# A change to a kernel

A Trainium2 kernel in Tile for eight cores. Each change is traced through the code before it is run; then its result is given, and at the end why.

## The inputs

From the reference program:

~~~python
kernel_name = 'mk_xattn_ffn_d1_seqx_r8_694b48'
~~~

The reference program's inputs, by name, type and shape, before any split over the cores:

~~~text
x: bfloat16 [8, 256, 128]
ctx_2048: bfloat16 [8, 512, 256]
L0_xattn_w_qkv: bfloat16 [384, 128]
L0_xattn_w_proj: bfloat16 [128, 128]
L0_xattn_b_proj: bfloat16 [128]
L0_ffn_conf_w: bfloat16 [8, 128]
L0_ffn_conf_b: bfloat16 [8]
L0_ffn_gate_w: bfloat16 [8, 512, 128]
L0_ffn_up_w: bfloat16 [8, 512, 128]
L0_ffn_down_w: bfloat16 [8, 128, 512]
L0_ffn_wealth: bfloat16 [8]
~~~

## The kernel

This version passes the check below. Lines that stand in the diff are not repeated here, as marked.

~~~python
from concourse import bass, mybir
from concourse.masks import make_identity
F32 = mybir.dt.float32
BF = mybir.dt.bfloat16
ACT = mybir.ActivationFunctionType
ALU = mybir.AluOpType
AX = mybir.AxisListType
ENG = mybir.EngineType
SAFE = 60.0
GROUPS = [list(range(8))]
def input_shard_spec():
    d = ("core_a", "core_b", "hbm")
    return {
        "x": (d, None, None),
        "ctx_2048": (d, None, None),
        "L0_ffn_gate_w": (d, None, None),
        "L0_ffn_up_w": (d, None, None),
        "L0_ffn_down_w": (d, None, None),
    }
def kernel(tc, ins, outs):
    nc = tc.nc
    out = outs[0]
    x, ctx = ins["x"], ins["ctx_2048"]
    NI = 2
    with (
# ... lines 26 to 34 stand in the diff
        nc.sync.dma_start(out=x_sb[:, 0, :], in_=x[0, 0:128, :])
        nc.sync.dma_start(out=wq_sb[:], in_=ins["L0_xattn_w_qkv"][:, :].rearrange("(t p) c -> p t c", p=128))
        nc.sync.dma_start(out=ctx_sb[:], in_=ctx[0].rearrange("(t p) c -> p t c", p=128))
        nc.sync.dma_start(out=x_sb[:, 1, :], in_=x[0, 128:256, :])
        gw_sb = cp.tile([128, 4, 128], BF, name="gw_sb")
        uw_sb = cp.tile([128, 4, 128], BF, name="uw_sb")
        dw_sb = cp.tile([128, 512], BF, name="dw_sb")
        nc.sync.dma_start(out=gw_sb[:], in_=ins["L0_ffn_gate_w"][0].rearrange("(t p) c -> p t c", p=128))
        nc.sync.dma_start(out=uw_sb[:], in_=ins["L0_ffn_up_w"][0].rearrange("(t p) c -> p t c", p=128))
        nc.sync.dma_start(out=dw_sb[:], in_=ins["L0_ffn_down_w"][0])
        wp_sb = cp.tile([128, 128], BF, name="wp_sb")
        nc.sync.dma_start(out=wp_sb[:], in_=ins["L0_xattn_w_proj"][:, :])
        cw_sb = cp.tile([8, 128], BF, name="cw_sb")
        nc.sync.dma_start(out=cw_sb[:], in_=ins["L0_ffn_conf_w"][:, :])
        bp_sb = cp.tile([128, 128], BF, name="bp_sb")
        nc.sync.dma_start(out=bp_sb[:], in_=ins["L0_xattn_b_proj"][:].partition_broadcast(128))
        cb_sb = cp.tile([1, 8], BF, name="cb_sb")
        nc.sync.dma_start(out=cb_sb[:], in_=ins["L0_ffn_conf_b"][:].unsqueeze(0))
        we_sb = cp.tile([128, 8], BF, name="we_sb")
        nc.sync.dma_start(out=we_sb[:], in_=ins["L0_ffn_wealth"][:].partition_broadcast(128))
        with tc.manual_schedule(engines={ENG.PE, ENG.Activation, ENG.DVE, ENG.Pool}):
            ident = cp.tile([128, 128], BF, name="ident")
            msk = cp.tile([128, 16], BF, name="msk")
            warm = cp.tile([128, 512], BF, name="warm")
            epst = cp.tile([128, 1], F32, name="epst")
            ones1 = cp.tile([1, 128], BF, name="ones1")
            hwe = cp.tile([128, 8], F32, name="hwe")
            neghalf = cp.tile([128, 1], F32, name="neghalf")
            vx = cp.tile([128, 6, 16, 9], BF, name="vx")
            iota8 = cp.tile([128, 8], F32, name="iota8")
            okt = cp.tile([16, 2], BF, name="okt")
            aT_fb = cp.tile([128, 256], BF, name="aT_fb")
            nc.vector.memset(warm[:], 0.0)
            nc.vector.memset(epst[:], 1e-5)
            wqm = cp.tile([128, 544], BF, name="wqm")
            nc.vector.memset(wqm[:], 0.0)
            qfull = cp.tile([128, 2, 16, 128], BF, name="qfull")
            nc.vector.memset(qfull[:, 0], 0.0)
            make_identity(nc, ident[:])
            nc.gpsimd.memset(msk[:], 1.0)
            nc.gpsimd.affine_select(out=msk[:], in_=msk[:], pattern=[[-8, 16]], base=0, channel_multiplier=1, compare_op=ALU.is_ge, fill=0.0)
            nc.gpsimd.affine_select(out=msk[:], in_=msk[:], pattern=[[8, 16]], base=7, channel_multiplier=-1, compare_op=ALU.is_ge, fill=0.0)
            nc.gpsimd.memset(neghalf[:], -0.5)
            nc.gpsimd.memset(ones1[:], 1.0)
            ones8 = cp.tile([128, 8], F32, name="ones8")
            nc.gpsimd.memset(ones8[:], 1.0)
            nc.gpsimd.memset(vx[:, :, :, 8:9], 1.0)
            nc.gpsimd.iota(iota8[:], pattern=[[1, 8]], base=0, channel_multiplier=0, allow_small_or_imprecise_dtypes=True)
            def ln_first(src):
                st = wp.tile([128, 6], F32, name="st")
                nc.vector.bn_stats(out=st[:], in_=src)
                return st
            def ln_second(st, act=False):
                mv = wp.tile([128, 2], F32, name="mv")
                rs = wp.tile([128, 1], F32, name="rs")
                nc.vector.bn_aggr(out=mv[:], in_=st[:])
                if act:
                    nc.scalar.activation(out=rs[:], in_=mv[:, 1:2], func=ACT.Sqrt, bias=epst[:])
                    nc.vector.reciprocal(out=rs[:], in_=rs[:])
                else:
                    nc.gpsimd.tensor_tensor(out=mv[:, 1:2], in0=mv[:, 1:2], in1=epst[:], op=ALU.add)
                    nc.gpsimd.tensor_tensor(out=rs[:], in0=mv[:, 1:2], in1=neghalf[:], op=ALU.pow)
                return mv, rs
            def ln_apply(src, dst, mv, rs):
                nc.vector.tensor_scalar(out=dst, in0=src, scalar1=mv[:, 0:1], scalar2=rs[:], op0=ALU.subtract, op1=ALU.mult)
            xn = cp.tile([128, 2, 128], BF, name="xn")
            wqT = cp.tile([128, 3, 128], BF, name="wqT")
            kT = cp.tile([128, 768], BF, name="kT")
            xnT = cp.tile([128, 256], BF, name="xnT")
# ... lines 104 to 114 stand in the diff
                for j in range(4):
                    nc.tensor.matmul(ps(j), wqm[:, j * 128:(j + 1) * 128], xnT[:, t * 128:(t + 1) * 128], start=True, stop=True)
                fills()
            def q_spread(t):
                for hq in range(4):
                    r = slice(hq * 32, hq * 32 + 32)
                    nc.vector.tensor_copy(out=qfull[r, t, hq * 4:hq * 4 + 4, :], in_=qblk[r, t])
# ... lines 122 to 129 stand in the diff
            nc.vector.tensor_copy(
                out=wqm[:].rearrange("p (j x) -> p j x", x=136)[:, :, 0:128].rearrange("p j (a b) -> p j a b", b=32)[:, :, :, 0:8],
                in_=ps[:, 0, :].rearrange("p (a j d) -> p j a d", j=4, d=8))
            st1 = ln_first(x_sb[:, 1, :])
            xn_transpose(0)
            for t in range(4):
                nc.tensor.transpose(psk[:, t, :], ctx_sb[:, t, 0:128], ident[:])
# ... lines 137 to 143 stand in the diff
            q_block(0, lambda j: psq[j // 2][:, (j % 2) * 128:(j % 2) * 128 + 128], q_fill0)
            ln_apply(x_sb[:, 1, :], xn[:, 1, :], mv1, rs1)
            q_spread(0)
            nc.gpsimd.memset(okt[:, 1:2], 1.0)
            nc.gpsimd.memset(qfull[:, 1], 0.0)
            nc.gpsimd.memset(aT_fb[:], 0.0)
            nc.gpsimd.tensor_copy(out=vx[:, 0:4, :, 0:8], in_=ctx_sb[:, :, 128:256].rearrange("p t (h d) -> p t h d", d=8))
            SC = 8 ** -0.5
            x1 = cp.tile([128, 2, 128], F32, name="x1")
            x2 = cp.tile([128, 2, 128], BF, name="x2")
            x2T = cp.tile([128, 256], BF, name="x2T")
            JOIN = (5, 6, 7)
            x2w = cp.tile([128, len(JOIN), 128], BF, name="x2w")
            x2wT = cp.tile([128, len(JOIN), 128], BF, name="x2wT")
            comb = cp.tile([128, 2, 8], F32, name="comb")
            xb = cp.tile([128, 2, 128], F32, name="xb")
            ob = cp.tile([128, 2, 128], BF, name="ob")
            wT = [cp.tile([128, 4, 128], BF, name=f"wT{j}") for j in range(3)]
            wall = [cp.tile([128, 8, 4, 128], BF, name=f"wall{j}") for j in range(3)]
            wpT = cp.tile([128, 128], BF, name="wpT")
            cwT = cp.tile([128, 8], BF, name="cwT")
# ... lines 165 to 171 stand in the diff
                        r = slice(hq * 32, hq * 32 + 32)
                        nc.tensor.matmul(sp[:, b, :], kT[r, kt * 128:(kt + 1) * 128], qblk[r, t, :, :].rearrange("p a b -> p (a b)"), start=True, stop=True)
                    else:
                        nc.tensor.matmul(sp[:, b, :], kT[:, kt * 128:(kt + 1) * 128],
                                         qfull[:, t, hq * 4:hq * 4 + 4, :].rearrange("p a b -> p (a b)"), start=True, stop=True)
            def s_exp(g):
                sp = sps.pop(g)
                pes[g] = pe = pp.tile([128, 2, 4, 128], BF, name="pe", tag="pe")
                nc.scalar.activation(out=pe[:].rearrange("p a b c -> p a (b c)"), in_=sp[:], func=ACT.Exp, scale=SC)
            def pv_unit(o, pe, j):
                for b in range(2):
                    u = 2 * j + b
                    kt, hq = u // 4, u % 4
                    for hh in range(4):
                        h = hq * 4 + hh
                        nc.tensor.matmul(o[:, h, :], pe[:, b, hh, :], vx[:, kt, h, :],
                                         start=(u == 0 and hh == 0), stop=(kt == 5), skip_group_check=True)
# ... lines 189 to 210 stand in the diff
                if j < 2:
                    nc.vector.tensor_copy(out=wT[j][:], in_=ps[:])
                else:
                    nc.vector.tensor_scalar(out=wT[j][:], in0=ps[:], scalar1=0.5, scalar2=None, op0=ALU.mult)
            def wgather():
                with tc.collective(replica_groups=GROUPS, shared_outs=[w[:] for w in wall], sems=3) as cc:
                    for j in range(3):
                        cc.remote_dma_broadcast_einops(
                            wall[j][:].rearrange("p r a b -> p r (a b)"), wT[j][:].rearrange("p a b -> p (a b)"), remote_sem=cc.sems[j], repeat="R p f -> S p R f")
# ... lines 220 to 226 stand in the diff
                nc.vector.tensor_copy(out=cwT[:], in_=ps[:, 1, 0:8])
                nc.gpsimd.tensor_scalar(out=hwe[:], in0=we_sb[:], scalar1=0.5, scalar2=None, op0=ALU.mult)
                for t in range(2):
                    nc.gpsimd.tensor_tensor(out=xb[:, t, :], in0=x_sb[:, t, :], in1=bp_sb[:], op=ALU.add)
            def chain(t, o):
                S = {}
                def d0():
                    rd = wp.tile([128, 16], F32, name="rd")
                    nc.vector.reciprocal(out=rd[:], in_=o[:, :, 8])
# ... lines 236 to 247 stand in the diff
                def p2b1():
                    S["st"] = ln_first(x1[:, t, :])
                def p2b2():
                    S["mv"], S["rs"] = ln_second(S["st"])
                def p2b():
                    p2b1()
                    p2b2()
# ... lines 255 to 265 stand in the diff
                    S["z"] = z = wp.tile([128, 8], F32, name="z")
                    nc.scalar.activation(out=z[:], in_=S["lg"][:], func=ACT.Tanh, scale=0.5)
                def p6a():
                    z = S["z"]
                    nc.vector.scalar_tensor_tensor(out=z[:], in0=z[:], scalar=1.0, in1=hwe[:], op0=ALU.add, op1=ALU.mult)
                    S["m8"] = m8 = wp.tile([128, 8], F32, name="m8")
                    nc.vector.max(out=m8[:], in_=z[:])
                def p6m():
                    z, m8 = S["z"], S["m8"]
                    S["mid"] = mid = wp.tile([128, 1], F32, name="mid")
                    nc.vector.tensor_scalar(out=mid[:], in0=m8[:, 0:1], scalar1=m8[:, 1:2], scalar2=-0.5, op0=ALU.add, op1=ALU.mult)
                def p6i():
                    z, m8 = S["z"], S["m8"]
                    S["i8"] = i8 = wp.tile([128, 8], mybir.dt.uint32, name="i8")
                    nc.vector.max_index(i8[:], m8[:], z[:])
                def p6b():
                    hot = wp.tile([128, 2, 8], F32, name="hot")
                    nc.vector.tensor_tensor(
                        out=hot[:], in0=iota8[:].unsqueeze(1).to_broadcast([128, 2, 8]),
                        in1=S["i8"][:, 0:2].unsqueeze(2).to_broadcast([128, 2, 8]), op=ALU.is_equal)
                    S["top"] = top = wp.tile([128, 8], F32, name="top")
                    nc.vector.tensor_tensor(out=top[:], in0=hot[:, 0, :], in1=hot[:, 1, :], op=ALU.add)
                def p6h():
                    S["hot"] = hot = wp.tile([128, 2, 8], F32, name="hot")
                    nc.vector.tensor_tensor(
                        out=hot[:], in0=iota8[:].unsqueeze(1).to_broadcast([128, 2, 8]),
                        in1=S["i8"][:, 0:2].unsqueeze(2).to_broadcast([128, 2, 8]), op=ALU.is_equal)
                def p7p():
                    hot, th = S["hot"], S["th"]
                    top = wp.tile([128, 8], F32, name="top")
                    nc.gpsimd.tensor_tensor(out=th[:], in0=th[:], in1=ones8[:], op=ALU.add)
                    nc.gpsimd.tensor_tensor(out=top[:], in0=hot[:, 0, :], in1=hot[:, 1, :], op=ALU.add)
                    nc.gpsimd.tensor_tensor(out=comb[:, t, :], in0=th[:], in1=top[:], op=ALU.mult)
                def x2_weigh():
# ... lines 300 to 352 stand in the diff
                hh = F[u]["hh"]
                for c in range(4):
                    h = hh[c // 2][:, c % 2, :] if isinstance(hh, list) else hh[:, c, :]
                    nc.tensor.matmul(dn[:], h, wall[2][:, e, c, :], start=(c == 0 and not (join and e != JOIN[0])), stop=(c == 3 and not (join and e != JOIN[-1])))
            def f_acc(u):
                t, e = u
                dn = F.pop(u)["dn"]
                if t == 0 or e not in JOIN:
                    sc = wp.tile([128, 128], F32, name="sc")
                    nc.scalar.activation(out=sc[:], in_=dn[:], func=ACT.Copy, scale=comb[:, t, e:e + 1])
# ... lines 363 to 384 stand in the diff
                with tc.collective(replica_groups=GROUPS, shared_outs=[every[:, t]], sems=1) as cc:
                    cc.remote_dma_broadcast_einops(every[:, t], ob[:, t, :], remote_sem=cc.sems[0], repeat="R p f -> S p R f")
                    cc.wait_inc(cc.sems[0], 16, acquire=[every[:, t]])
                nc.sync.dma_start(out=out[:, t * 128:(t + 1) * 128, :].rearrange("b p c -> p b c"), in_=every[:, t])
            sq = cp.tile([128, 1024], BF, name="sq")
            nmax = cp.tile([16, 4], F32, name="nmax")
            flag = cp.tile([1, 1], mybir.dt.int32, name="flag")
            af = cp.tile([128, 2, 16, 8], BF, name="af")
            def sq_ctx():
                nc.vector.tensor_tensor(out=sq[:, 0:512], in0=kT[:, 0:512], in1=kT[:, 0:512], op=ALU.mult)
            def sq_self():
# ... lines 396 to 413 stand in the diff
            def true_max_attention():
                for t in range(2):
                    with tc.For_i(0, 16) as h:
# ... lines 417 to 423 stand in the diff
                        nm = wp.tile([128, 1], F32, name="nm")
                        nc.vector.tensor_reduce(out=nm[:], in_=sf[:, 0:768], axis=AX.X, op=ALU.max)
# ... lines 426 to 432 stand in the diff
                        nc.vector.tensor_copy(out=pT[:], in_=pt[:])
                        of = sf[:, 768:777]
                        for kt in range(6):
                            nc.tensor.matmul(of, pT[:, kt, :], vx[:, kt, bass.ds(h, 1), :].rearrange("p a b -> p (a b)"), start=(kt == 0), stop=(kt == 5))
# ... lines 437 to 443 stand in the diff
                nc.vector.memset(qfull[:], 0.0)
                nc.vector.memset(vx[:, :, :, 0:8], 0.0)
                for pe in pes.values():
                    nc.vector.memset(pe[:], 1.0)
                for o in O.values():
                    nc.vector.memset(o[:], 0.0)
                for sp in sps.values():
                    nc.vector.memset(sp[:], 0.0)
            def do_if():
                fv = nc.values_load(flag[0:1, 0:1], min_val=0, max_val=1, skip_runtime_bounds_check_because="only whether it is zero is used")
                with tc.If(fv, preferred_fallthrough_block=False):
                    true_max_attention()
            O = {}
# ... lines 457 to 463 stand in the diff
                def f():
                    if t not in C:
                        C[t] = chain(t, O[t])
                    C[t][n]()
                return f
            def fn(f, *a):
                return lambda: f(*a)
            us = [(0, e) for e in range(8)]
            items = {
                0: [],
                1: [self_kq],
                2: [fn(wtrans, 1), self_v],
                3: [fn(wtrans, 2), wgather, sq_ctx],
                4: [sq_self, norm_ctx],
                5: [norm_self, fn(pv, 0), fn(pv, 1)],
                6: [fn(pv, 2), fn(pv, 3), norm_count, norm_flag],
                7: [fn(pv, 4)],
                8: [do_if, self_q1, fn(q_spread, 1), fn(pv, 5)],
                9: [fn(pv, 6), fn(pv, 7)],
                10: [fn(pv, 8), fn(pv, 9)],
                11: [small_trans, fn(pv, 10)],
                12: [fn(pv, 11), ch(0, "d0")],
                13: [ch(0, "p1"), fn(pv, 12)],
                14: [ch(0, "p2a"), ch(0, "p2b"), fn(pv, 13)],
                15: [ch(0, "p2c"), fn(pv, 14)],
                16: [fn(pv, 15)],
                17: [ch(0, "p3"), fn(pv, 16)],
                18: [fn(f_gu_, us[0]), ch(0, "p4"), fn(pv, 17)],
                19: [fn(f_silu, us[0], True), ch(0, "p5"), fn(f_mul, us[0], True), ch(0, "p6a"), ch(0, "p6m"), ch(0, "p6i"), ch(0, "p6b"), fn(pv, 18)],
                20: [fn(pv, 19), fn(f_gu_, us[1])],
                21: [fn(pv, 20)],
                22: [fn(f_silu, us[1], True), ch(0, "p7a"), ch(0, "p7b"), fn(f_mul, us[1], True), fn(f_down, us[0]), fn(pv, 21)],
                23: [fn(pv, 22), fn(f_gu_, us[2]), fn(pv, 23)],
            }
            s_mm(0)
            s_mm(1)
            wtrans(0)
            self_x()
            for g in range(24):
                s_exp(g)
                if g + 2 < 24:
                    s_mm(g + 2)
                for f in items[g]:
                    f()
            units = [(0, e) for e in range(NI, 8)] + [(1, e) for e in range(8)]
            n = len(units)
# ... lines 510 to 525 stand in the diff
            def hook(h):
                for c in h.get(k, ()):
                    ch(1, c)()
            for k in range(n + 1):
                hook(act)
                if k + 1 < n - 1:
                    f_silu(units[k + 1])
                elif k + 1 == n - 1:
                    f_last_silu(units[k + 1])
                if k == 0:
                    f_acc(us[1])
                if k >= LAG:
# ... lines 538 to 543 stand in the diff
                    f_last_mul(units[k])
                hook(dve)
                if k >= 1:
                    f_down(units[k - 1])
                hook(pe)
                if 1 <= k < LAG - 1:
# ... lines 550 to 559 stand in the diff
~~~

## The check

Each version is built for the chip and then run in the instruction-level simulator with its race detector on. The run must end, and the outputs must be finite and agree with the reference within bounds. A version can fail by a data race, a semaphore race, a deadlock, NaN or inf, wrong values, a read of memory that it has not written, or a refusal by the build. The simulator fills memory that was never written with NaN and refuses most reads of bytes that still belong to an earlier tile. Tile gives a tile its slot at its first write; tiles of one tag take their slots in the order in which the code first writes them, while other ready work may be reordered; a deadlock over slots is found when the kernel is built.

## Change 1, to the kernel above

~~~diff
--- before.py
+++ after.py
@@ -26,9 +26,19 @@
         tc.sbuf_pool(name="const", bufs=1) as cp,
         tc.sbuf_pool(name="work", bufs=3) as wp,
         tc.sbuf_pool(name="pexp", bufs=9) as pp,
-        tc.psum_pool(name="psS", bufs=3) as psS,
-        tc.psum_pool(name="psA", bufs=2) as psA,
+        tc.psum_pool(name="ps", bufs=1) as psp,
     ):
+        BANK = 2048
+        late = []
+        def s_tile(shape, dt, name):
+            return psp.tile(shape, dt, name=name, tag="s", bufs=3, offset=0)
+        def bank_tile(b, shape, dt, name):
+            return psp.tile(shape, dt, name=name, tag=f"b{b}", bufs=1, offset=b * BANK)
+        def a_tile(shape, dt, name):
+            if not late:
+                return psp.tile(shape, dt, name=name, tag="a", bufs=2, offset=6 * BANK)
+            late[0] += 1
+            return bank_tile((3, 6, 7)[late[0] % 3], shape, dt, name)
         x_sb = cp.tile([128, 2, 128], BF, name="x_sb")
         wq_sb = cp.tile([128, 3, 128], BF, name="wq_sb")
         ctx_sb = cp.tile([128, 4, 256], BF, name="ctx_sb")
@@ -104,11 +114,11 @@
             qT = cp.tile([128, 256], BF, name="qT")
             qblk = cp.tile([128, 2, 4, 128], BF, name="qblk")
             def warm_up(n):
-                ps = psS.tile([128, 2, 512], F32, name="wps", tag="s")
+                ps = s_tile([128, 2, 512], F32, "wps")
                 for i in range(n):
                     nc.tensor.matmul(ps[:, 0, :], warm[:, 0:128], warm[:], start=True, stop=True)
             def xn_transpose(t):
-                ps = psA.tile([128, 128], BF, name="pst", tag="a")
+                ps = a_tile([128, 128], BF, "pst")
                 nc.tensor.transpose(ps[:], xn[:, t, :], ident[:])
                 nc.vector.tensor_copy(out=xnT[:, t * 128:(t + 1) * 128], in_=ps[:])
             def q_block(t, ps, fills):
@@ -122,8 +132,8 @@
             warm_up(6)
             mv0, rs0 = ln_second(ln_first(x_sb[:, 0, :]), True)
             nc.scalar.preload_act_table_set("exp_and_others")
-            ps = psS.tile([128, 3, 128], BF, name="pst", tag="s")
-            psk = psS.tile([128, 4, 128], BF, name="pst", tag="s")
+            ps = s_tile([128, 3, 128], BF, "pst")
+            psk = s_tile([128, 4, 128], BF, "pst")
             for t in range(3):
                 nc.tensor.transpose(ps[:, t, :], wq_sb[:, t, :], ident[:])
             ln_apply(x_sb[:, 0, :], xn[:, 0, :], mv0, rs0)
@@ -137,7 +147,7 @@
             nc.scalar.copy(out=kT[:, 0:512], in_=psk[:].rearrange("p a b -> p (a b)"))
             mv1, rs1 = ln_second(st1)
             nc.vector.tensor_copy(out=wqT[:], in_=ps[:])
-            psq = [psA.tile([128, 512], F32, name="psq", tag="a") for _ in range(2)]
+            psq = [a_tile([128, 512], F32, "psq") for _ in range(2)]
             def q_fill0():
                 for b, e in ((0, nc.vector.tensor_copy), (1, nc.scalar.copy)):
                     e(out=qblk[:, 0, 2 * b:2 * b + 2, :], in_=psq[b][:, 0:256].rearrange("p (j c) -> p j c", c=128))
@@ -165,7 +175,7 @@
             sps, pes = {}, {}
             def s_mm(g):
                 t, j = divmod(g, 12)
-                sps[g] = sp = psS.tile([128, 2, 512], F32, name="sp", tag="s")
+                sps[g] = sp = s_tile([128, 2, 512], F32, "sp")
                 for b in range(2):
                     kt, hq = divmod(2 * j + b, 4)
                     if g < 2:
@@ -189,22 +199,22 @@
             def self_x():
                 xn_transpose(1)
             def self_kq():
-                qk = psA.tile([128, 2, 256], F32, name="qk", tag="a")
+                qk = a_tile([128, 2, 256], F32, "qk")
                 nc.tensor.matmul(qk[:, 0, :], wqT[:, 1, :], xnT[:], start=True, stop=True)
                 nc.tensor.matmul(qk[:, 1, :], wqT[:, 0, :], xnT[:], start=True, stop=True)
                 nc.vector.tensor_copy(out=kT[:, 512:768], in_=qk[:, 0, :])
                 nc.vector.tensor_copy(out=qT[:], in_=qk[:, 1, :])
             def self_q1():
-                psq = psA.tile([128, 4, 128], F32, name="psq", tag="a")
+                psq = a_tile([128, 4, 128], F32, "psq")
                 q_block(1, lambda j: psq[:, j, :], lambda: nc.vector.tensor_copy(out=qblk[:, 1], in_=psq[:]))
             def self_v():
-                vs = psA.tile([128, 2, 128], F32, name="vs", tag="a")
+                vs = a_tile([128, 2, 128], F32, "vs")
                 for t in range(2):
                     nc.tensor.matmul(vs[:, t, :], xnT[:, t * 128:(t + 1) * 128], wqT[:, 2, :], start=True, stop=True)
                 nc.vector.tensor_copy(out=vx[:, 4:6, :, 0:8], in_=vs[:].rearrange("p t (h d) -> p t h d", d=8))
             def wtrans(j):
                 srcw = (gw_sb, uw_sb, dw_sb)[j]
-                ps = psA.tile([128, 4, 128], BF, name="pst", tag="a")
+                ps = a_tile([128, 4, 128], BF, "pst")
                 for t in range(4):
                     s = srcw[:, t, :] if j < 2 else srcw[:, t * 128:(t + 1) * 128]
                     nc.tensor.transpose(ps[:, t, :], s, ident[:])
@@ -220,7 +230,7 @@
                     for j in range(3):
                         cc.wait_inc(cc.sems[j], 16, acquire=[wall[j][:]])
             def small_trans():
-                ps = psA.tile([128, 2, 128], BF, name="pst", tag="a")
+                ps = a_tile([128, 2, 128], BF, "pst")
                 nc.tensor.transpose(ps[:, 0, :], wp_sb[:], ident[:])
                 nc.tensor.transpose(ps[:, 1, 0:8], cw_sb[:], ident[0:8, 0:8])
                 nc.vector.tensor_copy(out=wpT[:], in_=ps[:, 0, :])
@@ -236,12 +246,12 @@
                     S["a"] = a = wp.tile([128, 16, 8], BF, name="a")
                     nc.vector.tensor_tensor(out=a[:], in0=o[:, :, 0:8], in1=rd[:].unsqueeze(2).to_broadcast([128, 16, 8]), op=ALU.mult)
                 def p1():
-                    ps = psA.tile([128, 128], BF, name="pst", tag="a")
+                    ps = a_tile([128, 128], BF, "pst")
                     nc.tensor.transpose(ps[:], S["a"][:].rearrange("p h d -> p (h d)"), ident[:])
                     S["aT"] = aT = wp.tile([128, 128], BF, name="aT")
                     nc.vector.tensor_copy(out=aT[:], in_=ps[:])
                 def p2a():
-                    pj = psA.tile([128, 128], F32, name="pj", tag="a")
+                    pj = a_tile([128, 128], F32, "pj")
                     nc.tensor.matmul(pj[:], aT_fb[:, t * 128:(t + 1) * 128], wpT[:], start=True, stop=False)
                     nc.tensor.matmul(pj[:], S["aT"][:], wpT[:], start=False, stop=True)
                     nc.vector.tensor_tensor(out=x1[:, t, :], in0=pj[:], in1=xb[:, t, :], op=ALU.add)
@@ -255,11 +265,11 @@
                 def p2c():
                     ln_apply(x1[:, t, :], x2[:, t, :], S["mv"], S["rs"])
                 def p3():
-                    ps = psA.tile([128, 128], BF, name="pst", tag="a")
+                    ps = a_tile([128, 128], BF, "pst")
                     nc.tensor.transpose(ps[:], x2[:, t, :], ident[:])
                     nc.vector.tensor_copy(out=x2T[:, t * 128:(t + 1) * 128], in_=ps[:])
                 def p4():
-                    S["lg"] = lg = psA.tile([128, 8], F32, name="lg", tag="a")
+                    S["lg"] = lg = a_tile([128, 8], F32, "lg")
                     nc.tensor.matmul(lg[:], ones1[:], cb_sb[:], start=True, stop=False)
                     nc.tensor.matmul(lg[:], x2T[:, t * 128:(t + 1) * 128], cwT[:], start=False, stop=True)
                 def p5():
@@ -300,53 +310,66 @@
                     for i, e in enumerate(JOIN):
                         nc.vector.tensor_scalar(out=x2w[:, i, :], in0=x2[:, t, :], scalar1=comb[:, t, e:e + 1], scalar2=None, op0=ALU.mult)
                 def x2_turn():
-                    ps = psA.tile([128, 4, 128], BF, name="pst", tag="a")
+                    ps = a_tile([128, 4, 128], BF, "pst")
                     for i in range(len(JOIN)):
                         nc.tensor.transpose(ps[:, i, :], x2w[:, i, :], ident[:])
-                    nc.vector.tensor_copy(out=x2wT[:], in_=ps[:, 0:len(JOIN), :])
+                    S["xw"] = ps
+                def x2_back():
+                    nc.vector.tensor_copy(out=x2wT[:], in_=S["xw"][:, 0:len(JOIN), :])
                 def p7a():
                     S["th"] = th = wp.tile([128, 8], F32, name="th8")
                     nc.scalar.activation(out=th[:], in_=S["z"][:], func=ACT.Tanh, bias=S["mid"][:])
                 def p7b():
                     nc.vector.scalar_tensor_tensor(out=comb[:, t, :], in0=S["th"][:], scalar=1.0, in1=S["top"][:], op0=ALU.add, op1=ALU.mult)
-                return dict(d0=d0, p1=p1, p2a=p2a, p2b=p2b, p2b1=p2b1, p2b2=p2b2, p2c=p2c, p3=p3, p4=p4, p5=p5, p6a=p6a, p6m=p6m, p6i=p6i, p6h=p6h, p7p=p7p, x2_weigh=x2_weigh, x2_turn=x2_turn, p6b=p6b, p7a=p7a, p7b=p7b)
+                return dict(d0=d0, p1=p1, p2a=p2a, p2b=p2b, p2b1=p2b1, p2b2=p2b2, p2c=p2c, p3=p3, p4=p4, p5=p5, p6a=p6a, p6m=p6m, p6i=p6i, p6h=p6h, p7p=p7p, x2_weigh=x2_weigh, x2_turn=x2_turn, x2_back=x2_back, p6b=p6b, p7a=p7a, p7b=p7b)
             def tokens(t, e, half):
                 if half == 1 and t == 1 and e in JOIN:
                     return x2wT[:, JOIN.index(e), :]
                 return x2T[:, t * 128:(t + 1) * 128]
             def f_gu(t, e):
-                gu = psS.tile([128, 2, 4, 128], F32, name="gu", tag="s")
+                gu = s_tile([128, 2, 4, 128], F32, "gu")
                 for half in range(2):
                     for c in range(4):
                         nc.tensor.matmul(gu[:, half, c, :], wall[half][:, e, c, :], tokens(t, e, half), start=True, stop=True)
                 return gu
             F = {}
             def f_gu_(u):
-                F[u] = {"gu": f_gu(*u)}
+                t, e = u
+                gu = f_gu(t, e)
+                F[u] = {"ga": gu[:, 0], "up": gu[:, 1]}
+            GATE, UP = (0, 4), (1, 5, 2)
+            def f_gu1(i):
+                t, e = u = units[i]
+                ga = bank_tile(GATE[(i - 1) % 2], [128, 4, 128], F32, "ga")
+                up = bank_tile(UP[(i - 1) % 3], [128, 4, 128], F32, "up")
+                for half, ps in enumerate((ga, up)):
+                    for c in range(4):
+                        nc.tensor.matmul(ps[:, c, :], wall[half][:, e, c, :], tokens(t, e, half), start=True, stop=True)
+                F[u] = {"ga": ga[:], "up": up[:]}
             def f_silu(u, tanh=False):
                 F[u]["sil"] = sil = wp.tile([128, 4, 128], BF, name="sil")
                 if tanh:
-                    nc.scalar.activation(out=sil[:], in_=F[u]["gu"][:, 0], func=ACT.Tanh, scale=0.5)
+                    nc.scalar.activation(out=sil[:], in_=F[u]["ga"], func=ACT.Tanh, scale=0.5)
                 else:
-                    nc.scalar.activation(out=sil[:], in_=F[u]["gu"][:, 0], func=ACT.Silu)
+                    nc.scalar.activation(out=sil[:], in_=F[u]["ga"], func=ACT.Silu)
             def f_mul(u, tanh=False, part=(0, 1)):
-                gu, sil = F[u]["gu"], F[u]["sil"]
+                ga, up, sil = F[u]["ga"], F[u]["up"], F[u]["sil"]
                 if tanh and 0 in part:
                     F[u]["th"] = th = wp.tile([128, 4, 128], BF, name="th")
-                    nc.vector.scalar_tensor_tensor(out=th[:], in0=sil[:], scalar=1.0, in1=gu[:, 0], op0=ALU.add, op1=ALU.mult)
+                    nc.vector.scalar_tensor_tensor(out=th[:], in0=sil[:], scalar=1.0, in1=ga, op0=ALU.add, op1=ALU.mult)
                 if tanh and 1 in part:
                     F[u]["hh"] = hh = wp.tile([128, 4, 128], BF, name="hh")
-                    nc.vector.scalar_tensor_tensor(out=hh[:], in0=gu[:, 1], scalar=0.5, in1=F[u]["th"][:], op0=ALU.mult, op1=ALU.mult)
+                    nc.vector.scalar_tensor_tensor(out=hh[:], in0=up, scalar=0.5, in1=F[u]["th"][:], op0=ALU.mult, op1=ALU.mult)
                 if not tanh:
                     F[u]["hh"] = hh = wp.tile([128, 4, 128], BF, name="hh")
-                    nc.vector.tensor_tensor(out=hh[:], in0=gu[:, 1], in1=sil[:], op=ALU.mult)
+                    nc.vector.tensor_tensor(out=hh[:], in0=up, in1=sil[:], op=ALU.mult)
             def f_down(u):
                 t, e = u
                 join = t == 1 and e in JOIN
                 if join and e != JOIN[0]:
                     dn = F["join"]
                 else:
-                    dn = psA.tile([128, 128], F32, name="dn", tag="a")
+                    dn = a_tile([128, 128], F32, "dn")
                 if join:
                     F["join"] = dn
                 F[u]["dn"] = dn
@@ -363,22 +386,17 @@
                     nc.gpsimd.tensor_tensor(out=(x1 if e < 7 else ob)[:, t, :], in0=sc[:], in1=x1[:, t, :], op=ALU.add)
                 elif e == JOIN[-1]:
                     nc.vector.tensor_tensor(out=ob[:, t, :], in0=dn[:], in1=x1[:, t, :], op=ALU.add)
-            def f_last_gu(u):
-                t, e = u
-                ga = psS.tile([128, 4, 128], F32, name="ga", tag="s")
-                up = psS.tile([128, 4, 128], F32, name="up", tag="s")
-                sil = wp.tile([128, 4, 128], BF, name="sil")
-                for half, ps in enumerate((ga, up)):
-                    for c in range(4):
-                        nc.tensor.matmul(ps[:, c, :], wall[half][:, e, c, :], tokens(t, e, half), start=True, stop=True)
-                F[u] = {"ga": ga, "up": up, "sil": sil}
             def f_last_silu(u):
-                nc.scalar.activation(out=F[u]["sil"][:], in_=F[u]["ga"][:], func=ACT.Silu)
+                F[u]["sil"] = []
+                for c in (0, 2):
+                    sil = wp.tile([128, 2, 128], BF, name=f"sil{c}")
+                    nc.scalar.activation(out=sil[:], in_=F[u]["ga"][:, c:c + 2], func=ACT.Silu)
+                    F[u]["sil"].append(sil)
             def f_last_mul(u):
                 F[u]["hh"] = []
                 for c in (0, 2):
                     hh = wp.tile([128, 2, 128], BF, name=f"hh{c}")
-                    nc.vector.tensor_tensor(out=hh[:], in0=F[u]["up"][:, c:c + 2], in1=F[u]["sil"][:, c:c + 2], op=ALU.mult)
+                    nc.vector.tensor_tensor(out=hh[:], in0=F[u]["up"][:, c:c + 2], in1=F[u]["sil"][c // 2][:], op=ALU.mult)
                     F[u]["hh"].append(hh)
             every = cp.tile([128, 2, 8, 128], BF, name="every")
             def send(t):
@@ -396,18 +414,18 @@
                 nc.vector.tensor_tensor(out=sq[:, 512:768], in0=kT[:, 512:768], in1=kT[:, 512:768], op=ALU.mult)
                 nc.vector.tensor_tensor(out=sq[:, 768:1024], in0=qT[:], in1=qT[:], op=ALU.mult)
             def norm_ctx():
-                pn = psA.tile([16, 512], F32, name="pn", tag="a")
+                pn = a_tile([16, 512], F32, "pn")
                 nc.tensor.matmul(pn[:], msk[:], sq[:, 0:512], start=True, stop=True)
                 nc.vector.tensor_reduce(out=nmax[:, 0:1], in_=pn[:], axis=AX.X, op=ALU.max)
             def norm_self():
-                pn = psA.tile([16, 2, 256], F32, name="pn", tag="a")
+                pn = a_tile([16, 2, 256], F32, "pn")
                 nc.tensor.matmul(pn[:].rearrange("p a b -> p (a b)"), msk[:], sq[:, 512:1024], start=True, stop=True)
                 nc.vector.tensor_reduce(out=nmax[:, 1:3], in_=pn[:], axis=AX.X, op=ALU.max)
                 nc.vector.scalar_tensor_tensor(out=nmax[:, 3:4], in0=nmax[:, 0:1], scalar=nmax[:, 1:2], in1=nmax[:, 2:3], op0=ALU.max, op1=ALU.mult)
                 nc.vector.tensor_scalar(out=okt[:, 0:1], in0=nmax[:, 3:4], scalar1=8.0 * SAFE * SAFE, scalar2=None, op0=ALU.is_le)
             pfs = {}
             def norm_count():
-                pfs[0] = pf = psA.tile([1, 1], F32, name="pf", tag="a")
+                pfs[0] = pf = a_tile([1, 1], F32, "pf")
                 nc.tensor.matmul(pf[:], okt[:, 0:1], okt[:, 1:2], start=True, stop=True)
             def norm_flag():
                 nc.vector.tensor_scalar(out=flag[:], in0=pfs[0][:], scalar1=15.5, scalar2=None, op0=ALU.is_lt)
@@ -417,7 +435,7 @@
                         ql_t = wp.tile([128, 128], BF, name="ql")
                         nc.vector.tensor_tensor(out=ql_t[:], in0=qT[:, t * 128:(t + 1) * 128], in1=msk[:, bass.ds(h, 1)].to_broadcast([128, 128]), op=ALU.mult)
                         ql = ql_t[:]
-                        sp = psS.tile([128, 2, 512], F32, name="sp", tag="s")
+                        sp = s_tile([128, 2, 512], F32, "sp")
                         sf = sp[:].rearrange("p a b -> p (a b)")
                         nc.tensor.matmul(sf[:, 0:512], ql, kT[:, 0:512], start=True, stop=True)
                         nc.tensor.matmul(sf[:, 512:768], ql, kT[:, 512:768], start=True, stop=True)
@@ -426,7 +444,7 @@
                         nc.vector.tensor_scalar(out=nm[:], in0=nm[:], scalar1=-SC, scalar2=None, op0=ALU.mult)
                         pq = wp.tile([128, 768], BF, name="pq")
                         nc.scalar.activation(out=pq[:], in_=sf[:, 0:768], func=ACT.Exp, scale=SC, bias=nm[:])
-                        pt = psA.tile([128, 6, 128], BF, name="pt", tag="a")
+                        pt = a_tile([128, 6, 128], BF, "pt")
                         for kt in range(6):
                             nc.tensor.transpose(pt[:, kt, :], pq[:, kt * 128:(kt + 1) * 128], ident[:])
                         pT = wp.tile([128, 6, 128], BF, name="pT")
@@ -437,7 +455,7 @@
                         rf = wp.tile([128, 1], F32, name="rf")
                         nc.vector.reciprocal(out=rf[:], in_=of[:, 8:9])
                         nc.vector.tensor_scalar(out=af[:, t, bass.ds(h, 1), :].rearrange("p a b -> p (a b)"), in0=of[:, 0:8], scalar1=rf[:], scalar2=None, op0=ALU.mult)
-                    pt = psA.tile([128, 128], BF, name="pt", tag="a")
+                    pt = a_tile([128, 128], BF, "pt")
                     nc.tensor.transpose(pt[:], af[:, t].rearrange("p h d -> p (h d)"), ident[:])
                     nc.vector.tensor_copy(out=aT_fb[:, t * 128:(t + 1) * 128], in_=pt[:])
                 nc.vector.memset(kT[:], 0.0)
@@ -457,7 +475,7 @@
             def pv(g):
                 t, j = divmod(g, 12)
                 if j == 0:
-                    O[t] = psA.tile([128, 16, 9], F32, name="o", tag="a")
+                    O[t] = a_tile([128, 16, 9], F32, "o")
                 pv_unit(O[t], pes.pop(g), j)
             C = {}
             def ch(t, n):
@@ -510,16 +528,18 @@
             f_silu(units[0], True)
             f_acc(us[0])
             ch(1, "d0")()
-            f_gu_(units[1])
+            f_gu1(1)
             f_mul(units[0], True, (0,))
             f_down(us[1])
             ch(1, "p1")()
-            f_gu_(units[2])
+            f_gu1(2)
             f_mul(units[0], True, (1,))
             ch(1, "p2a")()
+            late.append(-1)
             act = {6: ["p7a", "p7p"]}
             act_late = {4: ["p5", "p6a", "p6m"]}
-            dve = {1: ["p2b"], 3: ["p2c"], 5: ["p6i", "p6h"], 7: ["x2_weigh"]}
+            dve_early = {3: ["p2c"]}
+            dve = {1: ["p2b"], 5: ["p6i", "p6h"], 7: ["x2_weigh"], 9: ["x2_back"]}
             pe = {4: ["p4"]}
             pe_late = {3: ["p3"], 8: ["x2_turn"]}
             LAG = 6
@@ -538,6 +558,7 @@
                     f_acc(units[k - 2])
                     if k - 2 == 5:
                         send(0)
+                hook(dve_early)
                 if 0 < k < n - 1:
                     f_mul(units[k])
                 elif k == n - 1:
@@ -550,10 +571,8 @@
                     f_acc(units[k - 1])
                 hook(act_late)
                 if k >= 1:
-                    if k + 2 < n - 1:
-                        f_gu_(units[k + 2])
-                    elif k + 2 == n - 1:
-                        f_last_gu(units[n - 1])
+                    if k + 2 < n:
+                        f_gu1(k + 2)
                 hook(pe_late)
             f_acc(units[n - 1])
             send(1)
~~~

### Trace

1. Hunks in order.
 - Pools: psS and psA become one PSUM pool. Tag s has 3 slots from offset 0, tag a has 2 slots from 6*BANK, and tags b0..b7 have one bank each; `late` switches `a_tile`.
 - Renames to `s_tile` and `a_tile`: warm-up, transposes, q/k/v, scores, norms, chain, true-max.
 - `x2_turn` is split and a new `x2_back` copies to x2wT.
 - FFN: `F[u]` holds "ga" and "up"; new `f_gu1` uses GATE (0,4) and UP (1,5,2); `f_last_gu` is gone; the last silu is two halves, sil0 and sil2.
 - Schedule: `late.append(-1)`, `dve_early` with p2c, x2_back at k=9, `f_gu1(k + 2)`.

2. Geometry. A [128,2,512] F32 tile is 4096 bytes, two banks. Tag s is then banks 0-1, 2-3 and 4-5; tag a is banks 6 and 7. The largest a tile, [128,4,128] F32, is 2048 bytes, one bank. Eight banks in all, which matches the 16 KiB that the Trainium skill's PSUM page gives per partition. The b tags lie over the same banks, so the later tiles must wait for the s and a tiles there. Those waits come from Tile's tracking of tiles and releases; no printed line issues or omits one by hand.

3. Bank map of `f_gu1(i)`: `GATE[(i - 1) % 2]`, `UP[(i - 1) % 3]`. i=1: 0,1. i=2: 4,5. i=3: 0,2. i=4: 4,1. i=5: 0,5. i=6: 4,2. i=7: 0,1. i=13: 0,1. Late a tiles: `late[0]` goes -1 to 0, so banks 3, 6, 7, 3, and so on. Gate, up and late sets are {0,4}, {1,2,5} and {3,6,7}, which are disjoint.

4. Are gate and up released before reuse? In trip k, `f_silu(units[k + 1])`, then `f_mul(units[k])`, then `f_gu1(k + 2)`. Gate of unit k+2 reuses the bank of unit k, whose silu was written in trip k-1. Up of unit k+2 reuses that of unit k-1, multiplied in trip k-1. k=1: unit 3 takes gate 0 (unit 1, silu at k=0) and bank 2 (prior s tile). k=6: unit 8 takes bank 4 (unit 6, silu at k=5) and bank 2 (units 3, 6 rotation: 8-1=7, 7%3=1, so bank 5, not 2). Bank 5 last held unit 5, multiplied at k=5. k=11: unit 13 takes gate 0 (unit 11, silu at k=10) and up 1 (unit 10, mul at k=10). No instruction waits on a later one on its own engine.

5. Late banks run by hand. n = 6+8 = 14. k=1: down(0) bank 3, f_acc(0). k=2: down(1) bank 6. k=3: down(2) bank 7, then p3 bank 3 after f_acc(0). k=4: down(3) bank 6, after f_acc(1) at k=2; p4 bank 7, after f_acc(2) at k=3. k=5: down(4) bank 3, after p3's copy. k=6: f_acc(4), down(5) bank 6, after f_acc(3). k=7: f_acc(5), down(6) bank 7, after p5 read lg at k=4. k=8: down(7) bank 3, x2_turn bank 6 after f_acc(5). k=9: x2_back, down(8) bank 7 after f_acc(6). k=10: down(9) bank 3. k=11: down(10) bank 6, after x2_back. k=12: down(11) bank 7, after f_acc(8) at k=10; this is the join tile.

6. Join tile. Units 11, 12 and 13 accumulate in bank 7 with start only on e=5. Does anything else start in bank 7 between? No a tile is made after k=12, since `f_down` reuses `F["join"]`. The skill's PSUM page says that a first matmul clears a whole bank's bits; gate and up of 13 lie in banks 0 and 1. f_acc(11) and f_acc(12) only pop; f_acc(13) reads dn after down(13).

7. x2wT timing. x2_turn is written at k=8, x2_back at k=9 before `f_gu1(11)`, and unit 11 is (1,5), the first of JOIN. So x2wT is written before its first read. x2_weigh at k=7 reads comb from p7p at k=6 and x2 from p2c at k=3. p2c now precedes f_mul(3), and its mv and rs come from p2b at k=1.

8. The last unit. `F[u]["ga"]` is an AP, sliced [:, c:c+2]; sil0 and sil2 are [128,2,128], and `F[u]["sil"][c // 2]` gives 0 and 1. PSUM is read by ScalarE and VectorE, one PSUM input each. `f_down` accepts the hh list. The extra SBUF is 2 names x 3 x 512 bytes, 3 KiB, small. For unit 0, `f_gu_(us[2])` supplies "ga" and "up" as slices of an s tile with shape [128,4,128].

9. The transition from s tiles to fixed banks is the sharp spot. `f_gu1(1)` takes banks 0 and 1 while the s tile of units[0] is live until `f_mul(units[0], True, (1,))`. Could that tile sit in slot 0? On VectorE, part 1 comes after p1's copy, and p1's transpose follows `f_gu1(1)` on TensorE, so slot 0 would give a cycle.

10. Slot trace in tag order: wps 0; ps 1; psk 2; sp(0) takes 0. sp(1) takes whichever of ps and psk frees first, so slots 1 and 2 may swap. At g=8 the If's s tiles find only sp(8)'s slot free, so the rotation continues from it. Then sp(20), gu(us0), sp(21) and the next ones follow: if sp(22) takes sp(20)'s slot and gu(us1) takes gu(us0)'s, slot 0 carries gu(us0) and gu(us1), and gu(us2) follows sp(22) into slot 1 or 2. Step 9's cycle then does not form.

11. If gu(us0) freed before exp(20) ended, sp(22) would take slot 0 and gu(us2) after it. The order of that pair (VectorE's two multiplies against ScalarE's tanh and exp) is a schedule matter that the printed lines do not settle. The bank choice in the code, units 1 and 2 on banks 0-1 and 4-5 with bank 2 and bank 3 first used at k=1, fits gu(us2) in slot 1, which step 10 reaches.

12. With it in slot 1: `f_gu1(1)` waits for exp(23), issued earlier. `f_gu1(2)` in banks 4-5 waits for gu or sp tiles already consumed: f_mul(us1) stands at g=22. down(0) in bank 3 at k=1 waits for part 1 of f_mul(units[0]), issued before. Banks 6 and 7 hold dn(us1), read at k=0, and pj, read in p2a. These close.

13. Forecast. No wrong index, early read or shared bank was found; the rotations and the join hold. The riskiest access is `f_gu1(1)` into banks 0-1, closed by s_exp(23) freeing that slot, with a residual chance of a slot deadlock if the pool gives units[0] slot 0. A pass is expected.

Verdict before the run: it passes the check (chance of passing: 73 in 100).

### Result

The version passed the check.

## Why change 1 passed

A near version deadlocked:

~~~text
concourse.bass_interp.DeadlockException: Deadlock detected!
Tile ga_827 (needed by I-829, InstMatmult from kernel.py::347) is waiting for a slot of tag 'b2' of pool 'ps' (bufs=1); live tiles on the bytes of that tag's free slots: gu_801.
If tiles on the same bytes must be live at the same time, give one of them other bytes, for example with offset= or a larger ring window.
Core 0, ins I-830, InstMatmult from kernel.py::347 deadlocked waiting for instruction I-829, InstMatmult from kernel.py::347 to start in instruction I-830
Core 0, ins I-831, InstMatmult from kernel.py::347 deadlocked waiting for instruction I-830, InstMatmult from kernel.py::347 to start in instruction I-831
[cut]
~~~

From that version to this one:

~~~diff
--- before.py
+++ after.py
@@ -39,5 +39,5 @@
                 return psp.tile(shape, dt, name=name, tag="a", bufs=2, offset=6 * BANK)
             late[0] += 1
-            return bank_tile(5 + late[0] % 3, shape, dt, name)
+            return bank_tile((3, 6, 7)[late[0] % 3], shape, dt, name)
         x_sb = cp.tile([128, 2, 128], BF, name="x_sb")
         wq_sb = cp.tile([128, 3, 128], BF, name="wq_sb")
@@ -338,5 +338,5 @@
                 gu = f_gu(t, e)
                 F[u] = {"ga": gu[:, 0], "up": gu[:, 1]}
-            GATE, UP = (2, 0), (3, 1, 4)
+            GATE, UP = (0, 4), (1, 5, 2)
             def f_gu1(i):
                 t, e = u = units[i]
~~~

The weakest place is the stretch after `f_gu_(us[2])`. Its tile serves units[0] and stays live until `f_mul(units[0], True, (1,))`. In code order that multiply follows p1's VectorE copy. The copy needs p1's TensorE transpose, which stands after `f_gu1(1)`. So `f_gu1(1)` must not claim that tile's banks.

`GATE, UP = (0, 4), (1, 5, 2)` keeps it off them if the tile holds tag s slot 1, banks 2 and 3. Units 1 and 2 then take banks 0, 1 and 4, 5. Bank 2 is first claimed by `f_gu1(3)` at k=1, after part 1.

The near version had `GATE, UP = (2, 0), (3, 1, 4)`, so `f_gu1(1)` asked for banks 2 and 3. Its message says ga_827 waits for tag 'b2' with gu_801 live. Only `f_gu1` makes tiles named ga, and bank 2 goes first to unit 1's gate. Of the gu tiles only that of units[0] has a reader that waits behind those matmuls; us[0] and us[1] are multiplied at g=19 and g=22. So these are the gate tile of `f_gu1(1)` and the tile of units[0]. The printed lines then close the cycle: gate matmuls, release of gu_801, part 1, p1's copy, p1's transpose, gate matmuls.

The rule, from the message, is that a tile cannot start while another is live on its bytes. The printed orders close the loop. Tile found it while building, so no program resulted.

On a chip. No chip run of this version is shown, and a pass in the simulator leaves that open.

The trace in hindsight. The forecast was right, and step 9 decided it by naming the cycle.

Step 12, "`f_gu1(1)` waits for exp(23)", is false by step 10's own trace. There slot 0 last holds gu(us1), which `fn(f_mul, us[1], True)` at g=22 frees. sp(23) follows sp(21) in slot 2, banks 4 and 5, so exp(23) gates `f_gu1(2)`. Step 12 thus swaps the two waits: the f_mul(us1) that it sets against banks 4-5 frees banks 0 and 1. Step 13, "closed by s_exp(23) freeing that slot", repeats the error; the right closer is that multiply.

Step 4's "and bank 2" for unit 8 is false; it corrects itself to bank 5.

Step 11 guessed slot 1 from the bank choice, and step 12 rested on it. The near run's gu_801 on 'b2' supports the guess, and the pass settles the doubt about a slot deadlock.

To carry over. When tiles at fixed PSUM offsets replace a rotating tag, find which slot the last rotating tile holds and when its last reader runs. Then check that no fixed tile on those banks is first written by an instruction which that reader itself depends on.
